# A change to a kernel

A Trainium2 kernel in raw Bass. Each change is traced through the code before it is run; then its result is given, and at the end why.

## The inputs

From the reference program:

~~~python
kernel_name = 'mk_hybrid_d1_jaxref_r4_5c9068'
~~~

The reference program's inputs, by name, type and shape:

~~~text
L0_attn_a_x: float32 [4, 1024, 256]
L0_attn_a_ln_gamma: float32 [256]
L0_attn_a_ln_beta: float32 [256]
L0_attn_a_w_qkv: float32 [256, 768]
L0_attn_a_b_qkv: float32 [768]
L0_attn_a_w_out: float32 [256, 256]
L0_attn_a_b_out: float32 [256]
L0_attn_b_Wk: float32 [64, 256]
L0_attn_b_Wv: float32 [64, 256]
L0_attn_b_Wq: float32 [64, 256]
L0_attn_b_Wo: float32 [256, 64]
L0_attn_b_ckw: float32 [64, 4]
L0_attn_b_ckb: float32 [64]
L0_attn_b_cvw: float32 [64, 4]
L0_attn_b_cvb: float32 [64]
L0_attn_b_cqw: float32 [64, 4]
L0_attn_b_cqb: float32 [64]
L0_attn_b_mW1: float32 [64, 64]
L0_attn_b_mW2: float32 [64, 64]
L0_attn_b_aW: float32 [64, 256]
L0_attn_b_ab: float32 [64]
L0_attn_b_eW: float32 [64, 256]
L0_attn_b_eb: float32 [64]
L0_attn_b_tW: float32 [64, 256]
L0_attn_b_tb: float32 [64]
L0_attn_b_norm_g: float32 [256]
L0_attn_b_gW: float32 [256, 256]
L0_attn_b_gb: float32 [256]
L0_ffn_weight: float32 [256, 256]
~~~

## The kernel

This version passes the check below. Parts that the changes do not touch are left out, as marked.

~~~python
from collections import namedtuple
from contextlib import ExitStack
import numpy as np
import concourse.bass as bass
from concourse import mybir
ALU = mybir.AluOpType
ACT = mybir.ActivationFunctionType
AX = mybir.AxisListType
F32 = mybir.dt.float32
F32R = mybir.dt.float32r
P = 128
B, T, C = 4, 1024, 256
TOK = B * T
H, HD = 16, 16
CH = C // P
CHUNK = 512
NCH = TOK // CHUNK
TPC = CHUNK // P
NT = TOK // P
LN_EPS = 1e-5
RMS_EPS = 1e-6
class Steps:
    def __init__(self, eng, sem):
        self.eng, self.sem, self.base, self.k = eng, sem, 0, 0
    def at(self, base):
        self.base, self.k = base, 0
    def did(self, ins):
        self.k += 1
        ins.then_inc(self.sem, 1)
    def settle(self):
        self.eng.wait_ge(self.sem, self.base + self.k)
# ... lines 32 to 34 left out
NCOLS = 20
# ... lines 36 to 39 left out
def moments(dve, steps, src, stats, mv, ready, passed):
    n = src.shape[1]
    for i in range(n):
        steps.did(dve.bn_stats(stats[:, i, :], src[:, i, :]))
    steps.settle()
    dve.sem_inc(passed, 1)
    for i in range(n):
        ins = dve.bn_aggr(mv[:, i, :], stats[:, i, :])
    ins.then_inc(ready, 1)
def normalise(dve, src, mv, rstd, dst, ready):
    n = src.shape[1]
    for i in range(n):
        ins = dve.tensor_scalar(dst[:, i, :], src[:, i, :], mv[:, i, 0:1], rstd[:, i:i + 1], ALU.subtract, ALU.mult)
    ins.then_inc(ready, 1)
# ... lines 54 to 60 left out
def inverse_deviation(pool, steps, var, const, tmp, rstd, ready):
    steps.did(pool.tensor_tensor(tmp, var, scalar(const, S_LN_EPS, tmp.shape), ALU.add))
    steps.settle()
    pool.tensor_tensor(rstd, tmp, scalar(const, S_MINUS_HALF, rstd.shape), ALU.pow).then_inc(ready, 1)
GH = 4
NG = B * H // GH
CG = GH * HD
QC = T // CHUNK
KT = T // P
PARTS = 2
# ... lines 71 to 75 left out
ROWS = P // 2
MROW = ROWS - 2
BASES = (0, P // 2)
STACK_LOADS = 16 * 2 * 2 * PAIRS
def r32(ap):
    return ap.bitcast(F32R)
SLOTS = 3
P_RING = 3
S_RING = 3
M_PAIRS = 2
M_MMS = GH * (CHUNK // P) * (T // CHUNK)
AHEAD = M_MMS // 2
def load_stacks(sp, qk_parts, stacks, g, slot):
    for qk, stack, part in ((0, stacks["q"], Q_PART), (1, stacks["k"], K_PART)):
        src = qk_parts[qk, bass.ds(g * CG, CG)].rearrange("(hp par d) a t -> par d a hp t", par=2, d=HD)
# ... lines 91 to 97 stand in the diff
        sems = []
        ctx.callback(retire, nc, sems)
# ... lines 100 to 106 stand in the diff
        parts = sb("parts", [P, 2, 4, PARTS, CHUNK])
        stats, mv = sb("stats", [P, NCH, TPC, 6]), sb("mv", [P, NCH, TPC, 2])
        ln_mul, ln_add = sb("ln_mul", [P, 2]), sb("ln_add", [P, 2])
        tmp, rstd = sb("var_eps", [P, NCH, 2, TPC]), sb("rstd", [P, NCH, 2, TPC])
        shift, gain = sb("shift", [P, NCH, TPC]), sb("gain", [P, NCH, TPC])
        small, ones = sb("small", [P, 8]), sb("ones", [P, P])
        size, wt, beta = (v_all[:, i].rearrange("p (g k) c -> p g (k c)", g=CH) for i in range(NG - 3, NG))
# ... lines 114 to 118 left out
        wq_in, wt_in, vec_in, rows_in, later_in = map(sem, ("w_qkv_loaded", "w_ffn_loaded", "columns_loaded", "rows_loaded", "later_weights"))
        consts, pool_own, ones_placed, stacks_zeroed = map(sem, ("pool_constants", "pool_steps", "ones_placed", "stacks_zeroed"))
        whi_ready, wlo_ready, beta_ready, col_bias, row_bias, col_biased, row_biased = map(sem, (
            "weights_hi", "weights_lo", "beta", "column_bias", "row_bias", "column_biased", "row_biased"))
        hTlo_ready = sem("hT_lo")
        row_sums, total, scale_taken, ternary_steps = map(sem, ("row_sums", "total", "scale_taken", "ternary_steps"))
        own, passed, var_ready, rstd_ready, sums_ready = map(sem, ("vector_steps", "passed", "variance", "rstd", "gain_and_shift"))
        h_ready, hT_turned, hT_ready, x_taken = map(sem, ("h", "hT_in_psum", "hT", "x_plus_y"))
        qk_ready, hi_ready, lo_ready, v_ready, v_taken = map(sem, ("qk_in_psum", "hi", "lo", "v_in_psum", "v_taken"))
# ... lines 128 to 132 left out
        def _(sp):
            for n in range(NCH):
                sp.dma_start(x_all[:, tiles(n)], x_c[n]).then_inc(x_in[n], 16)
# ... lines 136 to 139 left out
            for n in range(NCH):
                b, half = divmod(n, T // CHUNK)
                if n == 2:
                    sp.wait_ge(stacks_zeroed, 2 * SLOTS)
# ... lines 144 to 157 left out
            sp.wait_ge(ones_placed, 16 * 2 * SLOTS)
# ... lines 159 to 161 left out
        def _(pool):
            made = Steps(pool, consts)
            steps = Steps(pool, pool_own)
            ident, i2 = const["ident"], const["ident2"]
# ... lines 166 to 270 left out
                ternary.did(dve.tensor_scalar(const["ternary_scale"][:], small[:, 1:2], 1.0, None, ALU.mult))
# ... lines 272 to 301 left out
        def _(act):
# ... lines 303 to 312 left out
            def plus_y(n):
                act.wait_ge(sums_ready, 2 * n + 2)
                act.wait_ge(h_ready, n + 1)
                for i in range(TPC):
                    at = x_all[:, TPC * n + i]
# ... lines 318 to 402 left out
def sums_of(oT, batches, per_head):
    rows = slice(batches.start * NG // B * P, batches.stop * NG // B * P)
# ... lines 405 to 407 left out
def load_heads(sp, oT, inverse, heads, n):
    b, half = divmod(n, T // CHUNK)
    at = slice(half * CHUNK, (half + 1) * CHUNK)
    for c in range(CH):
        rows = (NG // B * b + 2 * c) * P
        src = oT[rows:rows + 2 * P, at].rearrange("(h two d) t -> two h d t", two=2, d=HD)[0]
        sp.dma_start(heads["o"][n % 2][:, c], src).then_inc(heads["loaded"][n % 2], 16)
        sums = inverse[H * b + H // CH * c:H * b + H // CH * (c + 1), at]
        sp.dma_start(heads["inverse"][n % 2][:, c], sums.unsqueeze(1).to_broadcast([H // CH, HD, CHUNK])).then_inc(heads["loaded"][n % 2], 16)
def divide_heads(pool, heads, n):
# ... lines 418 to 424 stand in the diff
        def sem(name):
            return ctx.enter_context(nc.semaphore("p2_" + name))
        q_st, k_st, stack_in = stacks["q"], stacks["k"], stacks["loaded"]
        v_st = [sb(f"v_ones{i}", [P, KT, GH, 2 * HD]) for i in range(SLOTS)]
        prob = [sb(f"prob{i}", [P, GH, CHUNK]) for i in range(P_RING)]
        maxes = sb("maxes", [P, M_MMS // 4, 2, 2])
        maxm = sb("maxm", [P, M_MMS // 2])
# ... lines 432 to 435 left out
        ps_m = ctx.enter_context(nc.psum_tensor("ps_m", [P, M_PAIRS, 2, CHUNK], F32))
        ps_o = ctx.enter_context(nc.psum_tensor("ps_o", [P, CHUNK], F32))
        ones_set, v_set = sem("ones_set"), sem("v_placed")
        m_ready, m_taken, m_turned = sem("scores_for_max"), sem("max_taken"), sem("max_turned")
        m_in = [sem(f"max_rows_placed{i}") for i in range(QC)]
        m_stored = [sem(f"max_stored{i}") for i in range(QC)]
        neg_rows = nc.dram_tensor("neg_rows", (QC, 32, P), F32).ap()
        s_ready = sem("scores_for_exp")
# ... lines 444 to 449 stand in the diff
        EXPS, UNITS = GH * QC * KT, QC * KT
        block = ctx.enter_context(nc.Block())
        @block.sync
        def _(sp):
            def place_max(g, slot, qc):
                half = QC * g + qc
# ... lines 456 to 459 left out
                for par, base in enumerate(BASES):
                    sp.dma_start(q_st[slot][base + MROW:base + ROWS, :, qc * CHUNK:(qc + 1) * CHUNK], rows_of[par]).then_inc(m_in[qc], 16)
# ... lines 462 to 468 stand in the diff
                    load_stacks(sp, qk_parts, stacks, g + 2, (u + 2) % SLOTS)
# ... lines 470 to 477 stand in the diff
                    load_heads(sp, oT, inverse, heads, 1)
                store(g, 0)
                if not last:
                    place_max(g + 1, (u + 1) % SLOTS, 0)
                else:
                    store(g, 1)
            place_max(0, 0, 0)
            for g in range(3):
                group(g, g, first=g == 0)
            for it in range(1, 4):
                for u in range(3):
                    group(3 * it + u, u)
            for g in range(12, NG):
                if g == NG - 3:
# ... lines 492 to 498 stand in the diff
        def _(pool):
            def place_v(g, slot, first=False):
                if not first:
                    pool.wait_ge(pv_done, UNITS * (g - 2) + 2)
                pool.tensor_copy(v_st[slot][:, :, :, 0:HD],
                                 v_all[:, bass.ds(g, 1)].rearrange("p g k (h d) -> p (g k) h d", d=HD)).then_inc(v_set, 1)
            for i in range(SLOTS):
                pool.memset(v_st[i][:, :, :, HD:], 1.0).then_inc(ones_set, 1)
                place_v(i, i, first=True)
            for n in range(NCH):
                at = x_all[:, TPC * n:TPC * n + TPC]
                pool.tensor_tensor(at, at, rows[:, ROW_BOUT:ROW_BOUT + 1].to_broadcast([P, TPC, C]), ALU.add).then_inc(bias_added, 1)
# ... lines 511 to 513 left out
            place_v(NG - 1, 0)
            norm_g = rows[:, ROW_NORMG:ROW_NORMG + 1]
            pool.tensor_tensor(const["w_gate"][:], const["w_gate"][:], norm_g.to_broadcast([P, CH, C]), ALU.mult).then_inc(bias_added, 1)
# ... lines 517 to 522 stand in the diff
        def _(act):
            act.sem_inc(exp_done, S_RING)
            def take_o(g, qc):
                act.wait_ge(pv_done, UNITS * g + KT * (qc + 1) + 2)
                act.wait_ge(o_out[qc], 16 * g)
                act.activation(o_sb[qc][:], ps_o[:], ACT.Copy).then_inc(o_taken, 1)
            def group(g, u, first=False):
                for qc in range(QC):
                    for kt in range(KT):
                        n = UNITS * g + KT * qc + kt
                        act.wait_ge(pv_done, n)
                        at = UNITS * u + KT * qc + kt
                        for h in range(GH):
                            act.wait_ge(s_ready, GH * n + h + 1)
                            act.activation(prob[at % P_RING][:, h], ps_s[:, (GH * at + h) % S_RING],
                                           ACT.Exp, scale=HD ** -0.5).then_inc(exp_done, 1)
                        if kt == 0 and not (first and qc == 0):
                            take_o(g - 1 if qc == 0 else g, 1 - qc)
# ... lines 541 to 548 left out
        def _(dve):
            steps = Steps(dve, own)
            def maxima(g, qc):
                half = QC * g + qc
                steps.at(3 * half)
                for i in range(M_MMS // 2):
                    dve.wait_ge(m_ready, M_MMS // 2 * half + i + 1)
                    dve.tensor_reduce(maxes[:, i // 2, i % 2], ps_m[:, i % M_PAIRS], AX.X, ALU.max).then_inc(m_taken, 1)
                by_head = maxes[:].rearrange("p (hp t) kc par -> p hp t kc par", hp=HP)
                dve.wait_ge(m_taken, M_MMS // 2 * (half + 1))
                steps.did(dve.tensor_tensor(maxm[:].rearrange("p (hp par t) -> p hp t par", hp=HP, par=2), by_head[:, :, :, 0], by_head[:, :, :, 1], ALU.max))
                steps.settle()
                steps.did(dve.tensor_scalar(r32(neg[:, 0]), maxm[:], -1.0, None, ALU.mult))
                steps.settle()
                steps.did(dve.scalar_tensor_tensor(out=neg[:, 1], in0=maxm[:], scalar=-1.0, in1=neg[:, 0],
                                                   op0=ALU.mult, op1=ALU.subtract))
                steps.settle()
                dve.wait_ge(m_in[qc], 32 * g)
                dve.transpose(negT[qc][:], neg[:].rearrange("p a b -> p (a b)")).then_inc(m_turned, 1)
            maxima(0, 0)
            maxima(0, 1)
# ... lines 570 to 583 stand in the diff
            def score_for_max(g, slot, qc, i):
                n = M_MMS // 2 * (QC * g + qc) + i // 2
                if i % 2 == 0 and not (isinstance(n, int) and n < M_PAIRS):
                    pe.wait_ge(m_taken, n - M_PAIRS + 1)
                hp, t, kc, base = i // 16, i // 4 % 4, i // 2 % 2, BASES[i % 2]
                q0 = qc * CHUNK + t * P
                ins = pe.matmul(ps_m[:, i // 2 % M_PAIRS, i % 2], r32(q_st[slot][base:base + MROW, hp, q0:q0 + P]),
# ... lines 591 to 593 left out
            def score(g, slot, qc, kt, h):
# ... lines 595 to 597 left out
                pair, rows = h // 2, slice(BASES[h % 2], BASES[h % 2] + ROWS)
                pe.wait_ge(exp_done, GH * n + h + 1)
                pe.matmul(ps_s[:, (GH * (UNITS * slot + KT * qc + kt) + h) % S_RING], r32(k_st[slot][rows, pair, kt * P:(kt + 1) * P]),
                          r32(q_st[slot][rows, pair, qc * CHUNK:(qc + 1) * CHUNK]), start=True, stop=True).then_inc(s_ready, 1)
            def weigh(g, slot, qc, kt, half):
                n = UNITS * g + KT * qc + kt
                queries = slice(half * CHUNK // 2, (half + 1) * CHUNK // 2)
                if half == 0:
                    pe.wait_ge(exp_done, GH * n + GH + S_RING)
                    if kt == 0:
                        pe.wait_ge(o_taken, QC * g + qc)
# ... lines 609 to 615 left out
            def weigh_last(g, u, qc, kt, half, first):
# ... lines 617 to 620 left out
                elif not first:
                    weigh(g - 1, (u - 1) % SLOTS, QC - 1, KT - 1, half)
            def scores_ahead(g, u, qc, kt, pair, last):
                nxt = (u + 1) % SLOTS
                if 2 * kt < KT:
                    to, i0 = ((g, u, 1) if qc == 0 else (g + 1, nxt, 0)), AHEAD + 4 * kt
                else:
                    to, i0 = (g + 1, nxt, qc), 4 * kt - AHEAD
# ... lines 629 to 634 stand in the diff
                    for kt in range(KT):
                        if qc == 0 and 2 * kt == KT and not last:
                            pe.wait_ge(stack_in[nxt], STACK_LOADS * ((g + 1 - nxt) // 3 + 1))
                        for pair in range(2):
# ... lines 639 to 644 stand in the diff
                score_for_max(0, 0, i // M_MMS, i % M_MMS)
            pe.wait_ge(ones_set, SLOTS)
            for g in range(3):
                group(g, g, first=g == 0)
# ... lines 649 to 652 left out
            for half in range(2):
                weigh(NG - 1, 0, QC - 1, KT - 1, half)
HALF = 64
LO, HI = slice(0, HALF), slice(HALF, P)
MC = 128
NM = T // MC
SMALL_C, SMALL_E, SMALL_AB, SMALL_F, SMALL_THETA, SMALL_K2 = range(6)
# ... lines 660 to 666 stand in the diff
        return ctx.enter_context(nc.semaphore("p3_" + name))
    def two(name, shape):
# ... lines 669 to 678 stand in the diff
    sig_ea, sig_t = sb("sig_ea", [P, CHUNK]), sb("sig_t", [P, CHUNK])
    eta, keep = two("eta", [P, CHUNK]), two("keep", [P, CHUNK])
    E, fz, kT = sb("E", [P, CHUNK]), two("fz", [P, CHUNK]), sb("kT", [P, TPC, HALF])
    eta_first, minus_idents = [tile[:, 0:CHUNK] for tile in pre[1]], sb("minus_idents", [P, TPC, MC])
    squares = sb("squares", [P, TPC, HALF])
    ab, C_, G, aqb = two("ab", [P, CHUNK]), two("C", [P, CHUNK]), two("G", [P, CHUNK]), two("aqb", [P, CHUNK])
# ... lines 685 to 690 left out
    w_ready, f_ready, gates_ready = map(sem, ("out_in_psum", "ffn_in_psum", "gates_in_psum"))
    x1_ready, x2_ready, gate_taken = map(sem, ("x1", "x2", "gates_taken"))
    var_z, rstd_z, z_ready, zT_turned, zT_ready = map(sem, ("var_z", "rstd_z", "z", "zT_in_psum", "zT"))
    var_h, rstd_h, h_ready, hT_turned, hT_ready = map(sem, ("var_h", "rstd_h", "hid", "hidT_in_psum", "hidT"))
    p_ready, p_taken, sig_ready, ln_ready, halo_set, pre_ready = map(sem, (
        "projections_in_psum", "projections_taken", "sigmoid_theta", "log_sigmoid", "halos", "oldest_taps"))
    mean_ready, gate_ready, th_ready, th_taken = map(sem, ("means_in_psum", "eta_and_keep", "theta_in_psum", "theta_taken"))
    conv, kv_ready, kv_taken, kq_ready, g_ready = map(sem, ("convolved", "kvT_in_psum", "kT_and_vT", "kq_in_psum", "G"))
    scanned, k2_ready, aqb_ready, kce_ready, zeros_set = map(sem, ("scans", "k_norms", "aqb", "kce", "zeros_set"))
    q_dup = [sem("q_doubled0"), sem("q_doubled1")]
    kv_out, early_out, late_out = ([sem(f"{k}_stored{s}") for s in range(2)] for k in ("kv", "ab_C", "later_terms"))
    sums_moved, inverted = sem("sums_moved"), sem("inverted")
    states_zeroed, zTlo_ready, last_taken = sem("states_zeroed"), sem("zT_lo"), sem("last_columns")
    own_z, own_h, own_c, own_s, own_p, passed = map(sem, (
# ... lines 705 to 709 left out
    def valid(n):
        return 0 <= n < NCH
    def by_tile(ap):
        return ap.rearrange("p (i t) -> p i t", t=MC)
    def on_sync(sp, first_keys):
        def store_early(n):
            s, at = n % 2, slice(CHUNK * n, CHUNK * (n + 1))
            sp.wait_ge(conv, 2 * n + 2)
            sp.dma_start(q_c[s][HI], q_c[s][LO]).then_inc(q_dup[s], 16)
            sp.dma_start(mem["kv"][:, at], kv_c[s][:]).then_inc(kv_out[s], 16)
        def store_scans(n):
            s, at = n % 2, slice(CHUNK * n, CHUNK * (n + 1))
            sp.wait_ge(scanned, n + 1)
            sp.dma_start(mem["ab"][:, at], ab[s][:]).then_inc(early_out[s], 16)
            sp.dma_start(mem["C"][:, at], C_[s][:]).then_inc(early_out[s], 16)
        def store_late(n):
            s, at, tiles = n % 2, slice(CHUNK * n, CHUNK * (n + 1)), slice(TPC * n, TPC * (n + 1))
            sp.wait_ge(g_ready, n + 1)
            sp.dma_start(mem["G"][:, at], G[s][:]).then_inc(late_out[s], 16)
            sp.wait_ge(kv_taken, n + 1)
            sp.dma_start(mem["vT"][:, tiles], vT[s][:]).then_inc(late_out[s], 16)
# ... lines 731 to 733 left out
            sp.dma_start(mem["small"][:, tiles], small[s][:]).then_inc(late_out[s], 16)
            sp.wait_ge(aqb_ready, n + 1)
            sp.dma_start(mem["aqb"][:, at], aqb[s][:]).then_inc(late_out[s], 16)
            sp.wait_ge(kce_ready, n + 1)
            sp.dma_start(mem["kce"][:, tiles], kce[s][:]).then_inc(late_out[s], 16)
        def load(n):
            sp.wait_ge(w_ready, 2 * (n - 2) + 2)
# ... lines 741 to 747 stand in the diff
                sp.wait_ge(sums_moved, 32)
            if it + 5 > 1 and valid(it + 5):
                load(it + 5)
# ... lines 751 to 764 left out
    def last_terms(sp):
        tiles, at = slice(TPC * (NCH - 1), TPC * NCH), slice(CHUNK * (NCH - 1), CHUNK * NCH)
        s = (NCH - 1) % 2
        sp.wait_ge(scanned, NCH)
        sp.dma_start(mem["ab"][:, at], ab[s][:]).then_inc(early_out[s], 16)
        sp.dma_start(mem["C"][:, at], C_[s][:]).then_inc(early_out[s], 16)
        sp.wait_ge(g_ready, NCH)
        sp.dma_start(mem["G"][:, at], G[s][:]).then_inc(late_out[s], 16)
        sp.wait_ge(kv_taken, NCH)
        sp.dma_start(mem["vT"][:, tiles], vT[s][:]).then_inc(late_out[s], 16)
# ... lines 775 to 777 left out
        sp.dma_start(mem["small"][:, tiles], small[s][:]).then_inc(late_out[s], 16)
        sp.wait_ge(aqb_ready, NCH)
        sp.dma_start(mem["aqb"][:, at], aqb[s][:]).then_inc(late_out[s], 16)
        sp.wait_ge(kce_ready, NCH)
        sp.dma_start(mem["kce"][:, tiles], kce[s][:]).then_inc(late_out[s], 16)
    def memory_terms(pool, n):
# ... lines 784 to 790 left out
        pool.tensor_tensor(aqb[s][:], ab[s][:], q_c[s][:], ALU.mult).then_inc(aqb_ready, 1)
        pool.wait_ge(kv_taken, n + 1)
        pool.wait_ge(last_taken, 4 * (n + 1))
        for j in range(2):
            last = small[s][:, :, j:j + 1].to_broadcast([P, TPC, HALF])
            ins = pool.tensor_tensor(kce[s][:, :, j * HALF:(j + 1) * HALF], kT[:], last, ALU.mult)
        ins.then_inc(kce_ready, 1)
    def on_gpsimd(pool):
# ... lines 799 to 808 left out
        for before, _, _, part in convolutions:
            pool.memset(before[0][part, 0:HALO], 0.0).then_inc(zeros_set, 1)
# ... lines 811 to 822 stand in the diff
                    pool.wait_ge(f_ready, 2 * (it + 2) + 1)
# ... lines 824 to 829 stand in the diff
        return ps_p[:, 1, 0:TPC] if n < NCH - 1 else ps_t[:, 1, 0:TPC]
    def on_scalar(act, first_sigmoids, first_a_squares, first_e_squares):
        def project_copies(n):
            s = n % 2
            theta_b = cols[HI, COL_THETA_B:COL_THETA_B + 1]
# ... lines 835 to 847 left out
            act.activation(sig_ea[:], ps_p[:, 2], ACT.Sigmoid, bias=cols[:, COL_GATE_B:COL_GATE_B + 1]).then_inc(p_taken, 1)
            act.wait_ge(sig_ready, 2 * n + 1)
            act.activation(sig_t[HI], sig_t[HI], ACT.Sigmoid).then_inc(sig_ready, 1)
        def oldest_taps(n):
# ... lines 852 to 861 left out
            for before, after, col, part in convolutions:
                act.activation(after[s][part], before[s][part, 0:CHUNK], ACT.Identity, bias=cols[part, col + 4:col + 5],
                               scale=cols[part, col:col + 1]).then_inc(pre_ready, 1)
# ... lines 865 to 867 left out
        def means(n):
# ... lines 869 to 873 left out
            act.activation(by_tile(eta_first[s][HI])[:, :, 0:1], by_tile(ps_p[HI, 0])[:, :, 0:1], ACT.Copy, scale=0.9, bias=0.05).then_inc(gate_ready, 1)
            act.wait_ge(mean_ready, 2 * n + 2)
            act.activation(by_tile(keep[s][:])[:, :, 1:], by_tile(ps_p[:, 1])[:, :, 1:], ACT.Copy, scale=-0.1, bias=1.0)
            act.activation(by_tile(fz[s][LO])[:, :, 0:1], by_tile(ps_p[LO, 1])[:, :, 0:1], ACT.Copy, scale=-0.1, bias=1.0).then_inc(gate_ready, 1)
        def theta(n):
# ... lines 879 to 881 left out
            act.activation(small[n % 2][:, :, SMALL_THETA], theta_ps(n), ACT.Copy, scale=0.02).then_inc(th_taken, 1)
# ... lines 883 to 897 left out
        def take_gates(n, k):
            act.wait_ge(gates_ready, 2 * n + k + 1)
            act.activation(gate_all[:, TPC * n + 2 * k:TPC * n + 2 * k + 2], ps_a[:, k], ACT.Copy).then_inc(gate_taken, 1)
        def copy_zT(n):
            act.wait_ge(zT_turned, n + 1)
            if n > 1:
                act.wait_ge(f_ready, 2 * (n - 2) + 2)
            act.activation(r32(zT[n % 2][:]), ps_t[:], ACT.Identity, scale=const["ternary_scale"][:]).then_inc(zT_ready, 1)
        def copy_hT(n):
# ... lines 907 to 909 left out
            act.activation(hT[n % 2][:], ps_t[:], ACT.Copy).then_inc(hT_ready, 1)
        act.wait_ge(zeros_set, ZEROS)
        for it in ITERATIONS:
            if valid(it + 1):
# ... lines 914 to 920 stand in the diff
                means(it + 1)
            if it == NCH - 1:
# ... lines 923 to 939 left out
    def scan_keeps(dve, steps_s, n):
# ... lines 941 to 947 left out
        dve.tensor_tensor_scan(C_[s][:], keep[s][:], E[:], 0.0, ALU.mult, ALU.add).then_inc(scanned, 1)
    def products_of_keys(dve, n):
# ... lines 950 to 952 left out
        dve.tensor_tensor(G[s][:], ps_p[:, 2], C_[s][:], ALU.mult).then_inc(g_ready, 1)
    def on_vector(dve, first_a, first_errors, first_gradients):
        steps_z, steps_h, steps_c, steps_s = Steps(dve, own_z), Steps(dve, own_h), Steps(dve, own_c), Steps(dve, own_s)
        def add_out(n):
            for k in range(2):
                dve.wait_ge(w_ready, 2 * n + k + 1)
                dve.tensor_tensor(x_of(n, 2 * k, 2 * k + 2), x_of(n, 2 * k, 2 * k + 2), ps_a[:, k], ALU.add).then_inc(x1_ready, 1)
            dve.wait_ge(x1_ready, 2 * n + 2)
            moments(dve, steps_z, x_of(n), stats[:, n % 2, 0], mv[:, n % 2, 0], var_z, passed)
        def put_z(n):
            dve.wait_ge(rstd_z, n + 1)
            if n:
                dve.wait_ge(zT_turned, n)
            normalise(dve, x_of(n), mv[:, n % 2, 0], rstd[:, n % 2, 0], z, z_ready)
        def add_ffn(n):
            dve.wait_ge(z_ready, n + 1)
            for k in range(2):
                dve.wait_ge(f_ready, 2 * n + k + 1)
                dve.tensor_tensor(x_of(n, 2 * k, 2 * k + 2), x_of(n, 2 * k, 2 * k + 2), ps_a[:, k], ALU.add).then_inc(x2_ready, 1)
            dve.wait_ge(x2_ready, 2 * n + 2)
            moments(dve, steps_h, x_of(n), stats[:, n % 2, 1], mv[:, n % 2, 1], var_h, passed)
        def put_h(n):
            dve.wait_ge(rstd_h, n + 1)
# ... lines 976 to 995 left out
        def scan_e(n):
            if n:
                dve.wait_ge(last_taken, 4 * n)
            steps_s.did(dve.tensor_tensor_scan(E[:], eta[n % 2][:], minus_idents[:].rearrange("p i t -> p (i t)"), 0.0, ALU.mult, ALU.add))
        def lower_zT(n):
            dve.wait_ge(zT_ready, n + 1)
            if n:
# ... lines 1003 to 1019 stand in the diff
            if valid(it + 2):
# ... lines 1021 to 1027 stand in the diff
            if valid(it) and it < NCH - 1:
                scan_e(it)
            if valid(it) and it < NCH - 1:
# ... lines 1031 to 1035 left out
        first_gradients()
        scan_e(NCH - 1)
        scan_keeps(dve, steps_s, NCH - 1)
# ... lines 1039 to 1044 stand in the diff
                    ins = pe.matmul(ps_a[:, i // 2, i % 2], src[:, c, i * P:(i + 1) * P], weights[:, c], start=c == 0, stop=c == CH - 1)
            ins.then_inc(done, 1)
        def turn(src, done):
            for c in range(CH):
                for i in range(TPC):
                    ins = pe.transpose(ps_t[:, c, i * P:(i + 1) * P], src[:, i, c * P:(c + 1) * P], ident[:])
            ins.then_inc(done, 1)
        def out_products(n):
            pe.wait_ge(heads["divided"], n + 1)
            for k in range(2):
# ... lines 1055 to 1058 left out
                elif n:
                    pe.wait_ge(x1_ready, 2 * (n - 1) + k + 1)
# ... lines 1061 to 1068 left out
        def ffn_products(n):
            pe.wait_ge(zTlo_ready, n + 1)
            for k in range(2):
                if valid(n + 1):
                    pe.wait_ge(x1_ready, 2 * (n + 1) + k + 1)
# ... lines 1074 to 1082 left out
        def turn_z(n):
            pe.wait_ge(z_ready, n + 1)
            if n > 1:
                pe.wait_ge(hT_ready, n - 1)
            elif n:
                pe.wait_ge(zTlo_ready, n)
            turn(z, zT_turned)
        def turn_h(n):
            pe.wait_ge(h_ready, n + 1)
            if valid(n + 1):
                pe.wait_ge(zTlo_ready, n + 2)
# ... lines 1094 to 1133 left out
        for it in ITERATIONS:
            if valid(it + 1):
                projections(it + 1)
            if valid(it + 2):
# ... lines 1138 to 1144 stand in the diff
            if it == NCH - 1:
                gate_products(it, 1)
            if valid(it + 1):
# ... lines 1148 to 1152 left out
                theta(it + 1)
                if it == NCH - 2:
                    first_errors()
# ... lines 1156 to 1162 stand in the diff
    def sb(name, shape, dt=F32):
        return ctx.enter_context(nc.sbuf_tensor("p4_" + name, shape, dt))
    def sem(name):
        return ctx.enter_context(nc.semaphore("p4_" + name))
    def two(name, shape):
        return [sb(f"{name}{s}", shape) for s in range(2)]
    def flat(tile, rows, width, at=0):
# ... lines 1170 to 1193 left out
    zT, zT_lo = sb("zT", [P, CH, B * P]), m.zT_lo
    norms, factor = sb("norms", [P, 6, B]), sb("factor", [P, B])
    ms, ms_last = sb("ms", [P, 3, B]), sb("ms_last", [P, 3, B])
    moments_of = [(sb("stats" + k, [P, B, 6]), sb("mv" + k, [P, B, 2]), sb("rstd" + k, [P, B]), sb("tmp" + k, [P, B])) for k in ("", "_last")]
    stats, mv, rstd, tmp = moments_of[0]
# ... lines 1199 to 1202 left out
    def cols(b, n):
# ... lines 1204 to 1208 left out
    z_ready, sg_ready, aF_ready, aT_ready = map(sem, ("z1_in_psum", "sigmoids_and_w2", "aF", "aT"))
    p_ready, e_ready, da_ready, slope_ready, lhs_ready = map(sem, ("predictions_in_psum", "eF_and_eT", "da_in_psum", "slope", "mixer_and_ace"))
    squares_a, squares_e, norm_ready, pow_ready, g_ready, st_ready, ws_ready = map(sem, (
        "a_norms", "e_norms", "gradient_norms", "inverse_norms", "gradients", "states_in_psum", "states"))
    z2_ready, sg2_ready, h_ready, ah_ready, G2_ready, hab_ready, r_ready, rF_ready = map(sem, (
        "z2_in_psum", "sigmoid_2", "h", "ah_in_psum", "G2", "h_scaled", "r_in_psum", "rF"))
    o_ready, ms_ready, rms_ready, gated, y_ready = map(sem, ("out_in_psum", "mean_squares", "inverse_rms", "gated", "y"))
    var_ready, rstd_ready, zn_ready, zT_turned, zT_ready, f_ready, x4_ready, x4_out = map(sem, (
        "variance", "rstd", "z", "zT_in_psum", "zT", "ffn_in_psum", "x4", "x4_stored"))
    zTlo_ready, shift_ready = sem("zT_lo"), sem("shift")
    da_taken, passed, gate_ready = sem("da_taken"), sem("passed"), sem("gate_biased")
# ... lines 1220 to 1223 left out
    def valid(c):
        return 0 <= c < NM
# ... lines 1226 to 1309 left out
    def on_tensor(pe):
        ident = const["ident"]
# ... lines 1312 to 1489 left out
            act.activation(r32(turned(zT, last_zT, k)), turned_ps(c, k), ACT.Identity, scale=const["ternary_scale"][:]).then_inc(zT_ready, 1)
# ... lines 1491 to 1525 left out
    def on_gpsimd(pool):
# ... lines 1527 to 1574 left out
        def deviation(c, k=None):
            _, mv, rstd, tmp = moments_of[c == LAST]
# ... lines 1577 to 1611 left out
    def on_vector(dve):
# ... lines 1613 to 1633 left out
            dve.scalar_tensor_tensor(out=r32(turned(zT_lo, last_zT_lo, k)), in0=turned_ps(c, k), scalar=const["ternary_scale"][:], in1=turned(zT, last_zT, k),
                                     op0=ALU.mult, op1=ALU.subtract).then_inc(zTlo_ready, 1)
# ... lines 1636 to 1677 left out
        def statistics(c, k=None):
            stats, mv, _, _ = moments_of[c == LAST]
# ... lines 1680 to 1684 left out
        def put_z(c, k=None):
            _, mv, rstd, _ = moments_of[c == LAST]
            dve.wait_ge(rstd_ready, upto(c, k))
            if c:
                dve.wait_ge(zT_turned, c)
            normalise(dve, part(x_c[c], k), part(mv, k), part(rstd, k), part(z, k), zn_ready)
        def add_ffn(c, k=None):
            for i in range(2) if k is None else (k,):
                dve.wait_ge(f_ready, 2 * c + i + 1)
                x_k = x_c[c][:, 2 * i:2 * i + 2]
                dve.tensor_tensor(x_k, x_k, ffn_ps(c)[:, i].rearrange("p (a n) -> p a n", a=2), ALU.add).then_inc(x4_ready, 1)
# ... lines 1696 to 1736 left out
        lower_zT(LAST, 0)
        lower_zT(LAST, 1)
        add_ffn(LAST - 1)
# ... lines 1740 to 1746 stand in the diff
        start = {k: [sb(f"{k}{i}", [P, B, MC]) for i in range(2)] for k in ("kF", "aF")}
        start.update(ws1=sb("ws1", [P, B, P]), ws2=sb("ws2", [P, B, P]), eF=sb("eF", [P, B, MC]), w2=sb("w2", [P, B, HALF]), rF=sb("rF", [P, B, MC]))
# ... lines 1749 to 1755 stand in the diff
        def _(sp):
            for tile, name in ((start["ws1"], "m1T"), (start["ws2"], "m2T")):
                sp.dma_start(tile[LO].rearrange("p b (j n) -> p (b j) n", j=2),
                             w[name].unsqueeze(1).to_broadcast([HALF, 2 * B, HALF])).then_inc(start["weights_loaded"], 16)
            then.on_sync(sp)
        @block.gpsimd
        def _(pool):
            first.on_gpsimd(pool)
            then.on_gpsimd(pool)
        @block.scalar
        def _(act):
            then.on_scalar(act)
        @block.vector
        def _(dve):
            then.on_vector(dve)
        @block.tensor
        def _(pe):
            then.on_tensor(pe)
_INS = ["x", "w_qkv", "cols", "row_vectors", "w_ffn", "w_out", "w_p", "w_gate", "w_o", "m1T", "m2T"]
def build(nc, t, out):
    with ExitStack() as ctx:
        def sb(name, shape, dt=F32):
            return ctx.enter_context(nc.sbuf_tensor(name, shape, dt))
        def dram(name, shape, dt=F32):
            return nc.dram_tensor(name, shape, dt).ap()
        cols, rows, x_all = sb("cols", [P, NCOLS]), sb("rows", [P, 4, C]), sb("x_all", [P, NT, C])
        const = {"ident": sb("ident", [P, P]), "minus_ident": sb("minus_ident", [P, P]), "ident2": sb("ident2", [P, HALF]),
                 "zeros": sb("zeros", [P, MC]), "mean": sb("mean", [P, P]), "scalars": sb("scalars", [P, len(SCALARS)]),
                 "ab_init": sb("ab_init", [P, 1]), "signed_mean": sb("signed_mean", [P, 1]), "ternary": sb("ternary", [P, CH, C]), "ternary_scale": sb("ternary_scale", [P, 1]),
                 "w_out": sb("w_out", [P, CH, C]), "w_p": sb("w_p", [P, CH, 3 * P]), "w_gate": sb("w_gate", [P, CH, C]), "w_o": sb("w_o", [P, C])}
        qk_parts = dram("qk_parts", (2, B * C, PARTS, T))
        oT, inverse = dram("oT", (NG * P, T)), dram("inverse_sums", (B * H, T))
# ... lines 1788 to 1803 stand in the diff
    memo = lambda n: inp["L0_attn_b_" + n]
    a = {"x": attn("x").reshape(TOK, C), "w_qkv": attn("w_qkv"), "w_out": attn("w_out"),
         "w_ffn": inp["L0_ffn_weight"].T, "w_gate": memo("gW").T, "w_o": memo("Wo").T, "m1T": memo("mW1").T, "m2T": memo("mW2").T,
         "w_p": np.concatenate([memo(n) for n in ("Wk", "Wv", "Wq", "tW", "eW", "aW")]).T}
    cols = np.zeros((P, NCOLS), np.float32)
    for v, at in ((attn("ln_gamma"), COL_GAMMA), (attn("ln_beta"), COL_BETA), (attn("b_qkv")[:2 * C], COL_BQK)):
        cols[:, at:at + v.size // P] = v.reshape(-1, P).T
    for part, at, n in ((LO, COL_KV, "ck"), (HI, COL_KV, "cv"), (LO, COL_Q, "cq")):
        cols[part, at:at + 4] = memo(n + "w")
        cols[part, at + 4] = memo(n + "b")
    for part, at, n in ((LO, COL_GATE_B, "eb"), (HI, COL_GATE_B, "ab"), (HI, COL_THETA_B, "tb")):
        cols[part, at] = memo(n)
# ... lines 1816 to 1833 left out
~~~

## The check

Each version is built for the chip and then run in the instruction-level simulator with its race detector on. The run must end, and the outputs must be finite and agree with the reference within bounds. A version can fail by a data race, a semaphore race, a deadlock, NaN or inf, wrong values, a read of memory that it has not written, or a refusal by the build. The simulator fills memory that was never written with NaN and refuses most reads of bytes that still belong to an earlier tile.

## Change 1, to the kernel above

~~~diff
--- before.py
+++ after.py
@@ -91,7 +91,7 @@
         for par, base in enumerate(BASES):
             for i in range(PAIRS):
                 sp.dma_start(stack[slot][base + i * HD:base + (i + 1) * HD], src[par][:, part[i]]).then_inc(stacks["loaded"][slot], 16)
-def project(nc, cols, rows, const, w, qk_parts, stacks, v_all, x_all, heads):
+def project(nc, cols, rows, const, w, qk_parts, stacks, v_all, x_all, heads, rows_1):
     with ExitStack() as ctx:
         def sb(name, shape, dt=F32):
             return ctx.enter_context(nc.sbuf_tensor("p1_" + name, shape, dt))
@@ -100,7 +100,7 @@
         def sem(name):
             sems.append(nc.alloc_semaphore("p1_" + name))
             return sems[-1]
-        hT, hT_lo = sb("hT", [P, 2, CH, CHUNK]), [sb(f"hT_lo{i}", [P, CH, CHUNK]) for i in range(2)]
+        hT, hT_lo = sb("hT", [P, 2, CH, CHUNK]), [rows_1["zT"], rows_1["zT_lo"]]
         wq = v_all[:, NG // 2:NG // 2 + 3].rearrange("p g k c -> p (g k c)").rearrange("p (g n) -> p g n", g=CH)
         h = [tile[:].rearrange("p a (b c) -> p (a b) c", c=C) for tile in heads["inverse"]]
         wq_hi, wq_lo = sb("wq_hi", [P, CH, 3 * C]), sb("wq_lo", [P, CH, 3 * C])
@@ -418,7 +418,7 @@
     pool.wait_ge(heads["loaded"][n % 2], 16 * 2 * CH * (n // 2 + 1))
     o = heads["o"][n % 2]
     pool.tensor_tensor(o[:], o[:], heads["inverse"][n % 2][:], ALU.mult).then_inc(heads["divided"], 1)
-def attend(nc, rows, const, x_all, qk_parts, stacks, v_all, oT, inverse, heads):
+def attend(nc, rows, const, x_all, qk_parts, stacks, v_all, oT, inverse, heads, rows_1):
     with ExitStack() as ctx:
         def sb(name, shape, dt=F32):
             return ctx.enter_context(nc.sbuf_tensor(name, shape, dt))
@@ -444,6 +444,9 @@
         exp_done, pv_done = sem("exp_done"), sem("pv_done")
         o_taken, o_out = sem("o_taken"), [sem(f"o_stored{i}") for i in range(QC)]
         own, bias_added = sem("vector_steps"), sem("out_bias_added")
+        z = v_st[(NG - 3) % SLOTS][:].rearrange("p k g d -> p (k g d)").rearrange("p (i c) -> p i c", c=C)
+        out_ready, x1_ready, own_rows, passed, var_ready, dev_steps, rstd_ready, z_ready, z_turned, zT_ready = map(sem, (
+            "out_in_psum", "x1", "row_steps", "passed", "variance", "deviation_steps", "rstd", "z", "zT_in_psum", "zT"))
         early = slice(0, B - 1)
         sums, per_head = sb("sums", [2 * H * (B - 1), CHUNK]), 2
         sums_in, inverted, inverse_out = sem("sums_loaded"), sem("inverted"), sem("inverses_stored")
@@ -462,7 +465,7 @@
             def store(g, qc):
                 sp.wait_ge(o_taken, QC * g + qc + 1)
                 sp.dma_start(oT[bass.ds(g * P, P), qc * CHUNK:(qc + 1) * CHUNK], o_sb[qc][:]).then_inc(o_out[qc], 16)
-            def group(g, u, load_ahead=True, first=False, last=False):
+            def group(g, u, load_ahead=True, first=False, last=False, inverses=False):
                 if load_ahead:
                     if not first:
                         sp.wait_ge(exp_done, EXPS * g + S_RING)
@@ -470,8 +473,8 @@
                 if not first:
                     store(g - 1, 1)
                 place_max(g, u, 1)
-                if last:
-                    sp.wait_ge(inverted, 1)
+                if inverses:
+                    sp.wait_ge(inverted, 2)
                     sp.dma_start(inverses_of(inverse, early, per_head), sums[:]).then_inc(inverse_out, 16)
                     sp.wait_ge(inverse_out, 16)
                     load_heads(sp, oT, inverse, heads, 0)
@@ -492,7 +495,7 @@
                     sp.wait_ge(o_out[0], 16 * g)
                     sp.wait_ge(o_out[1], 16 * (g - 1))
                     sp.dma_start(sums[:], sums_of(oT, early, per_head)).then_inc(sums_in, 16)
-                group(g, g % 3, load_ahead=g + 2 < NG, last=g == NG - 1)
+                group(g, g % 3, load_ahead=g + 2 < NG, last=g == NG - 1, inverses=g == NG - 2)
             for s in o_out:
                 sp.wait_ge(s, 16 * NG)
         @block.gpsimd
@@ -517,6 +520,10 @@
             pool.tensor_tensor(rows[:, ROW_GB:ROW_GB + 1], rows[:, ROW_GB:ROW_GB + 1], norm_g, ALU.mult).then_inc(bias_added, 1)
             divide_heads(pool, heads, 0)
             divide_heads(pool, heads, 1)
+            dev = Steps(pool, dev_steps)
+            for n in range(2):
+                pool.wait_ge(var_ready, n + 1)
+                inverse_deviation(pool, dev, rows_1["mv"][:, n, 0, :, 1], const, rows_1["tmp"][:, n, 0], rows_1["rstd"][:, n, 0], rstd_ready)
             pool.wait_ge(bias_added, NCH + 2)
             pool.wait_ge(heads["divided"], 2)
         @block.scalar
@@ -570,14 +577,37 @@
             for g in range(2):
                 maxima(g + 1, 0)
                 maxima(g + 1, 1)
+            def invert(k):
+                dve.wait_ge(sums_in, 16)
+                at = slice(k * CHUNK // 2, (k + 1) * CHUNK // 2)
+                dve.reciprocal(sums[:, at], sums[:, at]).then_inc(inverted, 1)
             for it in range(1, 5):
                 for u in range(3):
-                    maxima(3 * it + u, 0)
-                    maxima(3 * it + u, 1)
+                    for qc in range(QC):
+                        maxima(3 * it + u, qc)
+                        if 3 * it + u == NG - 2:
+                            invert(qc)
             maxima(NG - 1, 0)
             maxima(NG - 1, 1)
-            dve.wait_ge(sums_in, 16)
-            dve.reciprocal(sums[:], sums[:]).then_inc(inverted, 1)
+            def add_out(n):
+                for k in range(2):
+                    dve.wait_ge(out_ready, 2 * n + k + 1)
+                    x_k = x_all[:, TPC * n + 2 * k:TPC * n + 2 * k + 2]
+                    ins = dve.tensor_tensor(x_k, x_k, ps_m[:, n, k].rearrange("p (i c) -> p i c", c=C), ALU.add)
+                    ins.then_inc(x1_ready, 1)
+                dve.wait_ge(x1_ready, 2 * n + 2)
+                moments(dve, row_steps, x_all[:, TPC * n:TPC * n + TPC], rows_1["stats"][:, n, 0], rows_1["mv"][:, n, 0], var_ready, passed)
+            row_steps = Steps(dve, own_rows)
+            dve.wait_ge(bias_added, NCH)
+            add_out(0)
+            dve.wait_ge(rstd_ready, 1)
+            normalise(dve, x_all[:, 0:TPC], rows_1["mv"][:, 0, 0], rows_1["rstd"][:, 0, 0], z, z_ready)
+            add_out(1)
+            dve.wait_ge(z_turned, 1)
+            scale, zT, zT_lo = const["ternary_scale"][:], rows_1["zT"], rows_1["zT_lo"]
+            dve.tensor_scalar(r32(zT[:]), ps_m[:, 0], scale, None, ALU.mult).then_inc(zT_ready, 1)
+            dve.wait_ge(zT_ready, 1)
+            dve.scalar_tensor_tensor(out=r32(zT_lo[:]), in0=ps_m[:, 0], scalar=scale, in1=zT[:], op0=ALU.mult, op1=ALU.subtract)
         @block.tensor
         def _(pe):
             pe.sem_inc(pv_done, 2)
@@ -629,6 +659,24 @@
                 if not (last and to[1] == nxt):
                     for i in range(2):
                         score_for_max(*to, i0 + 2 * pair + i)
+            def begin_mixing(unit):
+                n, i = divmod(unit, TPC)
+                if unit == 0:
+                    pe.wait_ge(m_taken, M_MMS // 2 * QC * NG)
+                if n < 2:
+                    if i == 0:
+                        pe.wait_ge(heads["divided"], n + 1)
+                    for c in range(CH):
+                        ins = pe.matmul(ps_m[:, n, i // 2, i % 2 * C:(i % 2 + 1) * C], heads["o"][n][:, c, i * P:(i + 1) * P], const["w_out"][:, c],
+                                        start=c == 0, stop=c == CH - 1)
+                    if i % 2:
+                        ins.then_inc(out_ready, 1)
+                elif i < CH:
+                    pe.wait_ge(z_ready, 1)
+                    for j in range(TPC):
+                        ins = pe.transpose(ps_m[:, 0, i, j * P:(j + 1) * P], z[:, j, i * P:(i + 1) * P], const["ident"][:])
+                    if i == CH - 1:
+                        ins.then_inc(z_turned, 1)
             def group(g, u, last=False, first=False):
                 nxt = (u + 1) % SLOTS
                 for qc in range(QC):
@@ -639,6 +687,8 @@
                             score(g, u, qc, kt, 2 * pair)
                             score(g, u, qc, kt, 2 * pair + 1)
                             scores_ahead(g, u, qc, kt, pair, last)
+                            if last and pair and KT * qc + kt >= KT // 2:
+                                begin_mixing(KT * qc + kt - KT // 2)
                             weigh_last(g, u, qc, kt, pair, first)
             pe.wait_ge(stack_in[0], STACK_LOADS)
             for i in range(M_MMS + AHEAD):
@@ -660,7 +710,7 @@
 HALO = 3
 Mix = namedtuple("Mix", ("on_sync on_gpsimd on_scalar on_vector on_tensor keys_stored scans_stored terms_stored last_terms memory_terms scan_steps mean_ready aqb_ready kq_ready pre sig_ea sig_t vT kce zT hT G aqb kv_c q_c zT_lo eta keep ab C_ z hid ps_p ps_t ps_a states_zeroed th_ready f_ready gates_ready gate_ready th_taken hT_ready gate_taken g_ready kv_taken"))
 Remember = namedtuple("Remember", "on_sync on_gpsimd on_scalar on_vector on_tensor")
-def mix(ctx, nc, const, cols, oT, inverse, heads, x_all, gate_all, mem, states):
+def mix(ctx, nc, const, cols, oT, inverse, heads, rows_1, x_all, gate_all, mem, states):
     def sb(name, shape, dt=F32):
         return ctx.enter_context(nc.sbuf_tensor("p3_" + name, shape, dt))
     def sem(name):
@@ -669,10 +719,9 @@
         return [sb(f"{name}{s}", shape) for s in range(2)]
     w_out, w_t, w_p, w_gate = const["w_out"], const["ternary"], const["w_p"], const["w_gate"]
     o = heads["o"]
-    hT, zT, zT_lo = two("hT", [P, CH, CHUNK]), two("zT", [P, CH, CHUNK]), sb("zT_lo", [P, CH, CHUNK])
+    hT, zT, zT_lo = two("hT", [P, CH, CHUNK]), [rows_1["zT"], sb("zT1", [P, CH, CHUNK])], rows_1["zT_lo"]
     z, hid = sb("z", [P, TPC, C]), sb("hid", [P, TPC, C])
-    stats, mv = sb("stats", [P, 2, 2, TPC, 6]), sb("mv", [P, 2, 2, TPC, 2])
-    rstd, tmp = sb("rstd", [P, 2, 2, TPC]), sb("tmp", [P, 2, 2, TPC])
+    stats, mv, rstd, tmp = (rows_1[k] for k in ("stats", "mv", "rstd", "tmp"))
     pre = [two("pre_kv", [P, HALO + CHUNK]), two("pre_q", [P, HALO + CHUNK])]
     kv_c, q_c = two("kv_c", [P, CHUNK]), two("q_c", [P, CHUNK])
     convolutions = ((pre[0], kv_c, COL_KV, slice(0, P)), (pre[1], q_c, COL_Q, LO))
@@ -741,7 +790,7 @@
             load_heads(sp, oT, inverse, heads, n)
         sp.dma_start(late_sums[:], sums_of(oT, late, per_head)).then_inc(sums_moved, 16)
         for it in ITERATIONS:
-            if it == -2:
+            if it == -1:
                 sp.wait_ge(inverted, 1)
                 sp.dma_start(inverses_of(inverse, late, per_head), late_sums[:]).then_inc(sums_moved, 16)
             if it == 1:
@@ -811,12 +860,15 @@
         def deviation(n, k, var_ready, ready):
             pool.wait_ge(var_ready, n + 1)
             inverse_deviation(pool, steps, mv[:, n % 2, k, :, 1], const, tmp[:, n % 2, k], rstd[:, n % 2, k], ready)
+        def clear_states():
+            pool.wait_ge(rstd_h, 3)
+            for k, tile in enumerate(states):
+                pool.memset(tile, 0.0).then_inc(states_zeroed, 1)
+                pool.wait_ge(states_zeroed, k + 1)
+        pool.sem_inc(rstd_z, 2)
         pool.wait_ge(zeros_set, ZEROS)
-        for k, tile in enumerate(states):
-            pool.memset(tile, 0.0).then_inc(states_zeroed, 1)
-            pool.wait_ge(states_zeroed, k + 1)
         for it in ITERATIONS:
-            if valid(it + 3):
+            if it + 3 > 1 and valid(it + 3):
                 deviation(it + 3, 0, var_z, rstd_z)
             if it + 5 > 1 and valid(it + 5):
                 if valid(it + 2):
@@ -824,6 +876,8 @@
                 divide_heads(pool, heads, it + 5)
             if valid(it + 2):
                 deviation(it + 2, 1, var_h, rstd_h)
+            if it == 0:
+                clear_states()
             if valid(it) and it < NCH - 1:
                 memory_terms(pool, it)
     def theta_ps(n):
@@ -914,7 +968,7 @@
                 project_copies(it + 1)
             if valid(it + 1):
                 oldest_taps(it + 1)
-            if valid(it + 3):
+            if it + 3 > 0 and valid(it + 3):
                 copy_zT(it + 3)
             if valid(it + 1):
                 log_sigmoid(it + 1)
@@ -1003,17 +1057,20 @@
                 dve.wait_ge(f_ready, 2 * n)
             dve.scalar_tensor_tensor(out=r32(zT_lo[:]), in0=ps_t[:], scalar=const["ternary_scale"][:], in1=zT[n % 2][:],
                                      op0=ALU.mult, op1=ALU.subtract).then_inc(zTlo_ready, 1)
+        dve.sem_inc(x1_ready, 4)
+        for sem_z, n in ((var_z, 2), (z_ready, 1), (zT_ready, 1), (zTlo_ready, 1)):
+            dve.sem_inc(sem_z, n)
         dve.wait_ge(zeros_set, ZEROS)
         for it in ITERATIONS:
-            if it == -2:
+            if it == -1:
                 dve.wait_ge(sums_moved, 16)
                 dve.reciprocal(late_sums[:], late_sums[:]).then_inc(inverted, 1)
-            if valid(it + 3):
+            if it + 3 > 1 and valid(it + 3):
                 add_out(it + 3)
             if valid(it):
                 tap(it, 1)
                 tap(it, 2)
-            if valid(it + 3):
+            if it + 3 > 0 and valid(it + 3):
                 put_z(it + 3)
             if valid(it):
                 tap(it, 3)
@@ -1021,7 +1078,7 @@
                 add_ffn(it + 2)
             if valid(it) and it < NCH - 1:
                 scan_f(it)
-            if valid(it + 3):
+            if it + 3 > 0 and valid(it + 3):
                 lower_zT(it + 3)
             if valid(it + 2):
                 put_h(it + 2)
@@ -1039,6 +1096,8 @@
         products_of_keys(dve, NCH - 1)
     def on_tensor(pe, first_keys, first_errors, first_backward):
         ident = const["ident"]
+        pe.sem_inc(w_ready, 4)
+        pe.sem_inc(zT_turned, 1)
         def token_products(k, src, weights, done):
             for i in range(2 * k, 2 * k + 2):
                 for c in range(CH):
@@ -1138,7 +1197,7 @@
                 ffn_products(it + 2)
             if valid(it + 1):
                 gate_means(it + 1)
-            if valid(it + 3):
+            if it + 3 > 0 and valid(it + 3):
                 turn_z(it + 3)
             if valid(it):
                 key_products(it)
@@ -1156,7 +1215,7 @@
                     first_backward()
             if valid(it + 2):
                 turn_h(it + 2)
-            if valid(it + 4):
+            if it + 4 > 1 and valid(it + 4):
                 out_products(it + 4)
     return Mix(on_sync, on_gpsimd, on_scalar, on_vector, on_tensor, keys_stored, scans_stored, terms_stored, last_terms, memory_terms, own_s, mean_ready, aqb_ready, kq_ready, pre, sig_ea, sig_t, vT, kce, zT, hT, G, aqb, kv_c, q_c, zT_lo, eta, keep, ab, C_, z, hid, ps_p, ps_t, ps_a, states_zeroed, th_ready, f_ready, gates_ready, gate_ready, th_taken, hT_ready, gate_taken, g_ready, kv_taken)
 def remember(ctx, nc, const, rows, w, mem, x_all, gate_all, out, heads, start, m):
@@ -1740,7 +1799,7 @@
         add_ffn(LAST, 0)
         add_ffn(LAST, 1)
     return Remember(on_sync, on_gpsimd, on_scalar, on_vector, on_tensor)
-def mix_and_remember(nc, const, cols, rows, w, oT, inverse, heads, x_all, gate_all, mem, out):
+def mix_and_remember(nc, const, cols, rows, w, oT, inverse, heads, rows_1, x_all, gate_all, mem, out):
     with ExitStack() as ctx:
         def sb(name, shape):
             return ctx.enter_context(nc.sbuf_tensor("p4_" + name, shape, F32))
@@ -1749,7 +1808,7 @@
         start["weights_loaded"] = ctx.enter_context(nc.semaphore("p4_weights_loaded"))
         states = (start["ws1"][HI], start["ws2"][HI], start["kF"][0][HI], start["kF"][1][HI], start["aF"][0][HI], start["aF"][1][HI],
                   start["eF"][LO], start["w2"][LO], start["rF"][HI], const["w_o"][HI])
-        first = mix(ctx, nc, const, cols, oT, inverse, heads, x_all, gate_all, mem, states)
+        first = mix(ctx, nc, const, cols, oT, inverse, heads, rows_1, x_all, gate_all, mem, states)
         then = remember(ctx, nc, const, rows, w, mem, x_all, gate_all, out, heads, start, first)
         block = ctx.enter_context(nc.Block())
         @block.sync
@@ -1788,16 +1847,18 @@
         heads = {"o": [sb(f"heads{i}", [P, CH, CHUNK]) for i in range(2)], "inverse": [sb(f"inverse{i}", [P, CH, CHUNK]) for i in range(2)],
                  "loaded": [ctx.enter_context(nc.semaphore(f"heads{i}_loaded")) for i in range(2)],
                  "divided": ctx.enter_context(nc.semaphore("heads_divided"))}
+        rows_1 = {"zT": sb("zT0", [P, CH, CHUNK]), "zT_lo": sb("zT_lo", [P, CH, CHUNK]), "stats": sb("ln_stats", [P, 2, 2, TPC, 6]),
+                  "mv": sb("ln_mv", [P, 2, 2, TPC, 2]), "rstd": sb("ln_rstd", [P, 2, 2, TPC]), "tmp": sb("ln_tmp", [P, 2, 2, TPC])}
         with ExitStack() as attention:
             v_all = attention.enter_context(nc.sbuf_tensor("v_all", [P, NG, KT, CG], F32))
             stacks = {k: [attention.enter_context(nc.sbuf_tensor(f"{k}_stack{i}", [P, HP, T], F32)) for i in range(SLOTS)] for k in "qk"}
             stacks["loaded"] = [attention.enter_context(nc.semaphore(f"stack{i}_loaded")) for i in range(SLOTS)]
-            project(nc, cols, rows, const, t, qk_parts, stacks, v_all, x_all, heads)
-            attend(nc, rows, const, x_all, qk_parts, stacks, v_all, oT, inverse, heads)
+            project(nc, cols, rows, const, t, qk_parts, stacks, v_all, x_all, heads, rows_1)
+            attend(nc, rows, const, x_all, qk_parts, stacks, v_all, oT, inverse, heads, rows_1)
         mem = {"kv": dram("m_kv", (P, TOK)), "aqb": dram("m_aqb", (P, TOK)), "C": dram("m_C", (P, TOK)), "G": dram("m_G", (P, TOK)),
                "ab": dram("m_ab", (P, TOK)), "kce": dram("m_kce", (P, NT, P)), "vT": dram("m_vT", (P, NT, HALF)), "small": dram("m_small", (P, NT, 6))}
         gate_all = sb("gate_all", [P, NT, C])
-        mix_and_remember(nc, const, cols, rows, t, oT, inverse, heads, x_all, gate_all, mem, out.rearrange("b t c -> (b t) c"))
+        mix_and_remember(nc, const, cols, rows, t, oT, inverse, heads, rows_1, x_all, gate_all, mem, out.rearrange("b t c -> (b t) c"))
 _OUTS = [((B, T, C), "float32")]
 def lay_out(inp):
     attn = lambda n: inp["L0_attn_a_" + n]
~~~

### Trace

1. Hunks in order.
- `project` takes `rows_1`; `hT_lo` becomes `[rows_1["zT"], rows_1["zT_lo"]]`.
- `attend` gains `z` over `v_st[(NG-3) % SLOTS]` and ten semaphores.
- Sync's `group` does the inverse store and head loads at g=14 and waits `inverted` 2.
- Pool gets two deviations.
- DVE gets `invert(k)`, `add_out`, `normalise`, and the zT and zT_lo writes.
- PE gets `begin_mixing` into `ps_m`.
- `mix` uses `rows_1` for zT[0], zT_lo, stats, mv, rstd and tmp. It pre-increments w_ready 4, zT_turned 1, rstd_z 2, x1_ready 4, var_z 2, z_ready 1, zT_ready 1 and zTlo_ready 1. It skips the matching iterations, moves the late reciprocal to it == -1 and moves `clear_states` to it == 0.
- `build` allocates `rows_1`.

2. Space in phase 1, in bytes per partition.
- Globals: cols 80, rows 4096, x_all 32768, consts about 12596, heads 16384, v_all 32768, stacks 49152. Sum 147844.
- Phase 1: hT 8192, wq_hi/lo 12288, parts 32768, small tiles about 2352. Running sum 203444.
- `rows_1`: 8192 + 384 + 128 + 64 + 64 = 8832. Sum 212276.
- The limit is about 208 KiB, roughly 212,800, so a few hundred bytes remain. The net growth is only 640, since hT_lo moved. Lines 114 to 118 are left out. On the printed lines it fits, narrowly.
- Attend: 156676 + v_st 12288 + prob 24576 + sums 2048 + o_sb 4096 + under 1 KiB is about 200 KB, and fits.

3. Shape of `z`: v_st has KT·GH·2·HD = 8·4·32 = 1024 floats, which is 4 by 256. The slot is 13 % 3 = 1. Group 14 uses slot 2 and group 15 slot 0. Could PE still read slot 1? `normalise` waits rstd_ready 1, which follows var_ready, then out_ready, raised by a matmul in group 15. The Trainium skill's TensorE page says matmuls complete in program order, so group 13's reads are over. `place_v(NG - 1, 0)` writes slot 0 only.

4. `ps_m` reuse. It is [P,2,2,512], four banks. In the last group `scores_ahead` issues only for qc=0, kt 0..3 (to = (g,u,1), i 16..31). `begin_mixing` first runs at qc=0, kt=4, pair=1. It waits `m_taken` 16·2·16 = 512, and DVE raises exactly 16 per half over 32 halves. All maxima reads are therefore finished.

5. Units 0..11. Unit 0: n=0, i=0, bank 0 columns 0..255. Unit 1: bank 0 columns 256..511, then out_ready 1. Its `start` clears bits over the bank, but unit 0's group is already closed, and data is untouched. Units 2,3 use bank 1, units 4..7 banks 2 and 3. DVE reads `ps_m[:, n, k]` after 2n+k+1, a whole finished bank, while PE writes another. Unit 8 waits z_ready 1, after both reads of banks 0 and 1, then transposes into bank 0; unit 9 fills bank 1 and raises z_turned. DVE reads both only after that. Units 10, 11 do nothing because `i < CH` fails. No collision.

6. Deadlock question: unit 0 needs `divided` 1, thus heads loaded by sync in group 14. Sync there waits `inverted` 2, raised after maxima(14,1). Those scores come from PE group 13 qc=1 and group 14 qc=0 kt 0..3, before PE reaches group 15. `invert` waits `sums_in`, whose DMA is issued before group 13. Sync's preceding `place_max(14,u,1)` already depends on that half. Then `store(14,0)` and `place_max(15,...)` follow. No loop closes back on group 15.

7. Unit 8 waits z_ready. DVE has out_ready 2 from unit 3; Pool does both divides (both loads were issued in group 14) and then waits var_ready 1. DVE reaches `add_out(0)` after maxima(15,1); its transpose waits m_in[1] 480, which is the placement for group 14. Closed without PE's later units.

8. `sums` halves: invert(0) and invert(1) write columns 0..255 and 256..511, and the store waits for 2. Early sums need groups 0..11; sync waited o_out[0] 208 and o_out[1] 192, which covers them. Heads 0 and 1 need batch 0 only.

9. x_all: Pool adds the output bias, and DVE waits bias_added NCH = 8 before adding. The later two increments come after the eight in Pool's order. Moments: row_steps counts 4 then 8 and settles; `row_steps` is assigned before the first call. Loading of `w_out` is in left-out lines; whether its wait is in phase 1 is not shown.

10. Operand rules: the new DVE ops read at most one PSUM tensor each, with zT in SBUF and `scale` a [P,1] scalar. DVE waits zT_ready 1 before reading its own zT. Legal.

11. Phase 3, it = -2. PE ffn_products(0) waits zTlo_ready 1 and x1_ready 3,4: the presets give 1 and 4. put_z(1) waits rstd_z 2 and zT_turned 1, both preset. turn_z(1) waits z_ready 2 and zTlo_ready 1. copy_zT(1) waits zT_turned 2. lower_zT(1) waits zT_ready 2 and f_ready 2. turn_h(0) waits zTlo_ready 2, which DVE raises before put_h(0). Counts agree.

12. Could a preset and a real increment by another engine mix? ACT's zT_ready needs zT_turned 2, which needs DVE's z_ready, after the DVE presets. Similar for zT_turned and w_ready, whose presets are PE's own. rstd_z is Pool only. Clean.

13. Late order: sync load(2) at it=-3 waits w_ready 2, load(3) waits 4, both preset. out_products(2) is at it=-2. The inverse sums are sent at it=-1, and waited at it=1 before load(6), the first chunk of batch 3. Pool's clear_states at it=0 waits rstd_h 3: deviations for h ran at it=-2,-1,0, giving 3. The visible early consumer, first_errors, comes at it=NCH-2.

14. Block boundary. The last DVE instruction writes zT_lo with no increment, and Pool's second rstd has no waiter in attend, while phase 3 presets zTlo_ready and rstd_z with bare `sem_inc`. The Trainium skill's PSUM page says a sequencer increment is no completion signal but a drain is. Whether leaving a Block drains every engine is not printed. If it does not, this is a data race; the presets are plainly written on the assumption that it does.

15. Weighing: the counts, banks and aliases all close on printed lines. The riskiest new access is the handover of zT_lo and rstd across the block end, resting on the block's closing barrier; in the body it is `z` over `v_st[1]`, closed by `dve.wait_ge(rstd_ready, 1)`. Next comes the narrow phase 1 space. The forecast is a pass, with a data race the main alternative.

Verdict before the run: it passes the check (chance of passing: 71 in 100).

### Result

The version passed the check. It also gave the right result on a Trainium2 chip.

## Why change 1 passed

A near version failed with a data race:

~~~text
RaceCondition: Serialization hazard (Pool instruction with Q7 core 4 writing SBUF partitions 64-79 then Pool instruction with Q7 core 0 writing SBUF partitions 64-79): the earlier instruction is Pool instruction #145 and engine Pool is only synchronized with Pool instructions through #144 when the current instruction issues; two Q7 cores both reading, or both writing, the same 16 SBUF partitions at the same time can corrupt data and hang the Pool engine (seen on trn2 hardware). Make the Pool engine wait for the earlier instruction's completion before it issues the current one.
Earlier instruction:
[cut]
~~~

From that version to this one:

~~~diff
--- before.py
+++ after.py
@@ -862,4 +862,5 @@
             inverse_deviation(pool, steps, mv[:, n % 2, k, :, 1], const, tmp[:, n % 2, k], rstd[:, n % 2, k], ready)
         def clear_states():
+            pool.wait_ge(rstd_h, 3)
             for k, tile in enumerate(states):
                 pool.memset(tile, 0.0).then_inc(states_zeroed, 1)
~~~

The easily broken place is the move of the state clearing into `clear_states`, called at `it == 0` right after `deviation(it + 2, 1, var_h, rstd_h)`. That call ends in the `ALU.pow` instruction, which writes `rstd` on all 128 partitions, so core 4 writes partitions 64-79. The first memset clears `start["ws1"][HI]`, which starts at partition 64, so its core 0 writes 64-79.

The message states the rule: two Q7 cores must not write the same 16 partitions at once, and Pool must wait for the earlier completion. The Trainium skill's GPSIMD page agrees that consecutive Pool instructions are no barrier between cores.

The near version lacks only `pool.wait_ge(rstd_h, 3)`, and its message names exactly such a pair, core 4 then core 0 on 64-79. The printed part of the message names no line, but it counts Pool as synchronized through #144, which fits the `steps.settle()` before the `pow`, and the one added line waits on `rstd_h`, which that `pow` raises; so #145 is that `pow`. Deviations for h run at `it` = -2, -1 and 0, one increment each, so 3 is the completion of the latest one.

Later memsets (five more on `HI`, two on `LO`, then two on `HI`) are each held by `pool.wait_ge(states_zeroed, k + 1)`, and the last such wait also precedes `memory_terms(pool, 0)`. Before the change, the clearing stood directly after `pool.wait_ge(zeros_set, ZEROS)`, which protected the first memset.

The trace in hindsight. The forecast was right, but the place the near version exposes was not reasoned out. Step 13 counted `rstd_h` correctly to 3, yet treated it as ordering of iterations and never asked which Q7 cores touch partitions 64-79. The pass rested on steps 4 to 8 and 11 to 13, whose counts hold: 512 maxima, units 0 to 11, `inverted` 2. Step 14 left the block end open; the pass settles it for the simulator's race detector, and the chip run gave the right result without proving an order. Step 2 rested partly on left-out lines for space; the successful build settles that. Step 9's load of `w_out` lies in left-out lines, and the pass shows no fault there.

To carry over. When a Pool instruction whose operand starts at partition 64 is moved behind a full-partition Pool instruction, recount which Q7 core serves each 16 partitions in both, and find the wait on the earlier instruction's completion.
